# A change to a kernel

A Trainium2 kernel in raw Bass. Each change is traced through the code before it is run; then its result is given, and at the end why.

## The inputs

From the reference program:

~~~python
kernel_name = 'mk_xattn_ffn_d2_seqx_r8_f8cb85'
~~~

The reference program's inputs, by name, type and shape:

~~~text
x: float32 [16, 128, 128]
ctx_1024: float32 [16, 77, 128]
mask_BxSxS2_fk0: float32 [16, 128, 77]
mask_Bx1xSxS2_bf1: bool [16, 1, 128, 77]
L0_xattn_Wq: float32 [128, 128]
L0_xattn_bq: float32 [128]
L0_xattn_Wk: float32 [128, 128]
L0_xattn_bk: float32 [128]
L0_xattn_Wv: float32 [128, 128]
L0_xattn_bv: float32 [128]
L0_ffn_enc_W: float32 [128, 256]
L0_ffn_enc_b: float32 [256]
L0_ffn_s2c_W: float32 [256, 64]
L0_ffn_s2c_b: float32 [64]
L0_ffn_rW1: float32 [64, 64]
L0_ffn_rb1: float32 [64]
L0_ffn_rW2: float32 [64, 8]
L0_ffn_rb2: float32 [8]
L0_ffn_We1: float32 [8, 64, 128]
L0_ffn_be1: float32 [8, 128]
L0_ffn_We2: float32 [8, 128, 64]
L0_ffn_be2: float32 [8, 64]
L0_ffn_c2s_W: float32 [64, 256]
L0_ffn_c2s_b: float32 [256]
L0_ffn_dec_W: float32 [256, 128]
L0_ffn_dec_b: float32 [128]
L0_ffn_ln_g: float32 [128]
L0_ffn_ln_b: float32 [128]
L1_xattn_Wq: float32 [128, 128]
L1_xattn_bq: float32 [128]
L1_xattn_Wk: float32 [128, 128]
L1_xattn_bk: float32 [128]
L1_xattn_Wv: float32 [128, 128]
L1_xattn_bv: float32 [128]
L1_xattn_W0: float32 [128, 128]
L1_xattn_b0: float32 [128]
L1_ffn_Wr: float32 [128, 8]
L1_ffn_W1: float32 [8, 128, 192]
L1_ffn_W2: float32 [8, 192, 128]
L1_ffn_W3: float32 [8, 128, 192]
~~~

## The kernel

This version passes the check below. Parts that the changes do not touch are left out, as marked.

~~~python
from contextlib import ExitStack
import concourse.bass as bass
import numpy as np
from concourse import mybir
from concourse.alu_op_type import AluOpType as ALU
F32 = mybir.dt.float32
BF16 = mybir.dt.bfloat16
F32R = mybir.dt.float32r
ACT = mybir.ActivationFunctionType
AX = mybir.AxisListType
ds = bass.ds
P = 128
B, S, D = 16, 128, 128
SC = 77
TPG = 4
G = B // TPG
N = TPG * S
NH, DH = 16, 8
E = 8
# ... lines 20 to 23 left out
SA = 64
# ... lines 25 to 29 left out
CG = HG * SC
GH_SLOTS = -(-4 * N // CG)
DV = DH + 1
CT = 2 * SA + RB
HIDDEN = -float(2 ** 100)
EPS = 1e-5
NEG_BIG = -1e38
# ... lines 37 to 44 left out
PAIRS = TILE0[-1] // 2
STARTS = [t // 2 for t in TILE0]
RING = 6
# ... lines 48 to 50 left out
KC = 2 * TPG
# ... lines 52 to 54 left out
def xattn_ffn_program(nc, a, out):
    ctx = ExitStack()
    with ctx:
        def sb(name, shape, dt=F32):
            return ctx.enter_context(nc.sbuf_tensor(name, shape, dt))
        def sem(name):
            return ctx.enter_context(nc.semaphore(name))
        def room(*uses):
            size = lambda use: sum(int(np.prod(t[1][1:])) * (2 if t[2:] == (BF16,) else 4) for t in use)
            tensors = []
            for n, use in enumerate(uses):
                with ExitStack() as use_of_room:
# ... lines 67 to 69 left out
                    if keep is ctx and rest:
                        ctx.enter_context(nc.sbuf_tensor(f"rest_{use[0][0]}", [P, rest // 4], F32))
# ... lines 72 to 74 left out
        bres, bsel, bpart, goh1, incl, placed, placed2, t_past, t_skip = room(
# ... lines 76 to 81 left out
        ctxT, zt, y_out = room([("ctxT", [P, B, CT])], [("zt", [P, 2, KC, D]), ("y_out", [P, RING, 2, D])])
# ... lines 83 to 105 left out
        be2_x, be2_p, be2_s, geq, gkey, lg2 = room(
# ... lines 107 to 122 left out
        def col(name, rows=P):
# ... lines 124 to 134 left out
        rank = sb("rank", [P, E])
# ... lines 136 to 158 left out
        hid, xgT = room([("hid", [P, 2, N])], [("xgT", [P, 2, 2 * P])])
        sp2T = spT
        dc, dn, gsp = room([("dc", [P, TPG, D]), ("dn", [P, TPG, D])], [("gsp", [P, B, 96], BF16)])
# ... lines 162 to 167 stand in the diff
        gkx = sb("gkx", [P, 2, B])
        gd = sb("gd", [P, B])
        gw = sb("gw", [P, 2, B])
# ... lines 171 to 173 left out
        reset = sb("reset", [P, E, KC])
# ... lines 175 to 204 left out
        s_banks = ctx.enter_context(nc.psum_tensor("bank", [P, 4, 512], F32))
        bank = [s_banks[:, i, :] for i in range(4)] + \
               [ctx.enter_context(nc.psum_tensor(f"bank{i}", [P, 512], F32)) for i in range(4, 8)]
# ... lines 208 to 249 left out
        ln_shift = sem("ln_shift")
        ln_eps = sem("ln_eps")
        lo_eps = sem("lo_eps")
        ln_rstd = sem("ln_rstd")
        ln_applied = sem("ln_applied")
# ... lines 255 to 278 left out
        oS_done = sem("oS_done")
# ... lines 280 to 284 left out
        gd_done = sem("gd_done")
# ... lines 286 to 296 left out
        lo_rstd = sem("lo_rstd")
        dn_done = sem("dn_done")
        dg_done = sem("dg_done")
# ... lines 300 to 302 left out
        q1_done = sem("q1_done")
# ... lines 304 to 323 left out
        scan_done = sem("scan_done")
# ... lines 325 to 327 left out
        pos_ps = sem("pos_ps")
# ... lines 329 to 332 left out
        c_route = sem("c_route")
# ... lines 334 to 343 left out
        fy_ps = sem("fy_ps")
        y_done = sem("y_done")
# ... lines 346 to 358 left out
        LN_A, LN_B, LN_C, LN_D = 0, G, 2 * G, 3 * G
        block = ctx.enter_context(nc.Block())
        @block.sync
        def _(sp):
# ... lines 363 to 414 left out
            for rows, room_of, k in zip(xd, ROOM, (6, 6)):
                n = room_of * RW // P // k
                sp.dma_start(rows[:, :].rearrange("(p r) d -> p (r d)", p=P).rearrange("p (k n) -> p k n", k=k),
                             xw[:].rearrange("p s i t d -> p (s i t d)")[:, 0:n].unsqueeze(1)
                             .broadcast_to([P, k, n])).then_inc(blank, 16)
# ... lines 420 to 430 left out
            def load_results(g):
                for k in range(RING):
                    sp.wait_ge(st_y[k], 32 * (STARTS[RUN_OF[g] + 1] // RING))
                since(sp, res_done, (g - 1) * KC, 0)
                sp.dma_start(zt[:, g % 2, :, :], zd[KC * P * g:KC * P * (g + 1), :]
                             .rearrange("(p c) d -> p c d", p=P)).then_inc(ld_x[g], 16)
            def store(g):
                sp.wait_ge(res_done, (g + 1) * KC)
                sp.dma_start(out.rearrange("b s d -> s b d")[:, TPG * g:TPG * (g + 1), :],
# ... lines 440 to 447 stand in the diff
            load_results(3)
            store(2)
            store(3)
            sp.wait_ge(stored, 16 * G)
        @block.gpsimd
        def _(pool):
# ... lines 454 to 462 left out
            def ln_scale(n, s, back=G - 1, shifted=0):
                pool.wait_ge(ln_moments, (n + 1) * TPG)
                since(pool, ln_applied, n * TPG, -back * TPG)
                of = slice(s * TPG, (s + 1) * TPG)
                pool.tensor_scalar(var_eps[:, of], mom[:, of, 1], EPS, None, ALU.add).then_inc(ln_eps, 1)
                pool.wait_ge(ln_eps, n + 1)
                pool.tensor_tensor(rstd[:, of], var_eps[:, of], half[:], ALU.pow).then_inc(ln_rstd, 1)
                if shifted:
                    pool.tensor_scalar(shift[:, of], mom[:, of, 0], -1.0, None, ALU.mult).then_inc(ln_shift, 1)
                    pool.wait_ge(ln_rstd, n + 1)
                    pool.wait_ge(ln_shift, 2 * shifted - 1)
                    pool.tensor_tensor(shift[:, of], shift[:, of], rstd[:, of], ALU.mult).then_inc(ln_shift, 1)
# ... lines 475 to 522 left out
            for i, (whole, hi, lo) in enumerate(((flat(r_w1), r_w1_hi[:], r_w1_lo[:]), (we1[:], we1_hi[:], we1_lo[:]))):
                pool.tensor_copy(hi, whole).then_inc(w0_split, 1)
                pool.wait_ge(w0_split, 2 * i + 1)
                pool.tensor_tensor(lo, whole, hi.bitcast(F32), ALU.subtract).then_inc(w0_split, 1)
# ... lines 527 to 535 left out
            def key_block(b):
                pool.tensor_tensor(kblk[:, slot_of_batch(b), :].rearrange("p (h s) -> p h s", h=HG),
                                   k1T[:, b:b + 1, :].broadcast_to([P, HG, SC]),
                                   sel4[:, 2, :].unsqueeze(2).broadcast_to([P, HG, SC]), ALU.mult).then_inc(kb_done, 1)
            def add_bias(g):
                since(pool, x2_done, g, 0)
                pool.tensor_tensor(xb[:].rearrange("p (t d) -> p t d", t=TPG),
                                   x[:, ds(g * N, N)].rearrange("p (t d) -> p t d", t=TPG),
                                   ln_b[:].unsqueeze(1).broadcast_to([P, TPG, D]), ALU.add).then_inc(xb_done, 1)
            def decoded_scale(g):
                pool.wait_ge(lo_moments, (g + 1) * TPG)
                since(pool, x2_done, g, 0)
# ... lines 548 to 553 stand in the diff
            pool.wait_ge(c_route, 3)
            pool.affine_select(out=negtri[:], in_=negtri[:], compare_op=ALU.is_ge, fill=0.0, base=0,
                               pattern=[[-1, P]], channel_multiplier=1).then_inc(c_route, 1)
            pool.memset(reset[:, :, 0], 0.0).then_inc(c_route, 1)
            number = lambda y, pattern: pool.iota(y, pattern, base=0, channel_multiplier=0,
                                                  allow_small_or_imprecise_dtypes=True).then_inc(c_route, 1)
# ... lines 560 to 564 left out
            pool.memset(e_to[:], float(np.e)).then_inc(c_route, 1)
            pool.wait_ge(k1_done, 3)
            pool.wait_ge(c_sel, E + 10)
            for b in range(B - GH_SLOTS):
                key_block(b)
            pool.wait_ge(x1_done, B)
            for g in range(1, G):
                add_bias(g - 1)
                if g >= 2:
# ... lines 574 to 589 stand in the diff
                                   ALU.add).then_inc(xb_done, 1)
            def name_rows(g):
                if g < 2:
# ... lines 593 to 595 left out
                pool.iota(row_ids(slice(g % 2, g % 2 + 1)), [[1, 2], [2, TPG]], base=g * KC * S,
                          channel_multiplier=KC, allow_small_or_imprecise_dtypes=True).then_inc(id_done, 1)
                if g < 2:
                    pool.memset(row_flags(slice(g, g + 1)), 0.0).then_inc(id_done, 1)
            def scatter(g):
                pool.wait_ge(slots_done, g + 1)
                pool.wait_ge(ln_applied, (LN_D + g + 1) * TPG)
# ... lines 603 to 610 left out
            def send_back(p):
                pool.wait_ge(go_done, p + 1)
                pool.wait_ge(y_done, p + 1)
                for i in range(2):
                    pool.indirect_dma_start(zd[:, :], bass.IndirectOffsetOnAxis(ap=go_to[:, p, i:i + 1], axis=0),
                                            y_out[:, p % RING, i, :], None, bounds_check=NOWHERE + 2 * RING * P - 1,
                                            oob_is_err=False).then_inc(st_y[p % RING], 16)
            def odds(h):
                pool.wait_ge(gd_done, 2 * h + 4)
                pool.tensor_tensor(g_odds[:, 8 * h:8 * (h + 1)], e_to[:, 8 * h:8 * (h + 1)], gd[:, 8 * h:8 * (h + 1)],
# ... lines 621 to 630 stand in the diff
            ln_scale(LN_D + 3, 0, 0)
            scatter(2)
            name_rows(3)
# ... lines 634 to 636 left out
            for p in range(3, PAIRS):
# ... lines 638 to 640 left out
        def _(pe):
            mm, tr = nc.tensor.matmul, nc.tensor.transpose
# ... lines 643 to 653 left out
            def ln_transpose(n, bk=7):
# ... lines 655 to 658 left out
                rows = xn if n < LN_D else xw[:, (n - LN_D) % 2, 0, :, 0:D]
# ... lines 660 to 826 left out
            def spikes(g):
                pe.wait_ge(oS_done, g + 1)
                since(pe, sp2_done, g * 2, 0)
                for k in range(2):
                    mm(bank[5 + k][:], c2s_w[:, P * k:P * (k + 1)], oS[:], start=True, stop=True).then_inc(c2s_ps, 1)
# ... lines 832 to 843 left out
            def queries1(g, bk):
                pe.wait_ge(xnT_done, LN_C + g + 1)
                mm(bank[bk][:], w1T[:, 0, :], xnT[:], start=True, stop=True).then_inc(q1_ps, 1)
# ... lines 847 to 892 left out
            def scores1(b):
# ... lines 894 to 899 left out
                for k in range(4):
                    rows = slice(32 * k, 32 * (k + 1))
# ... lines 902 to 957 left out
            def attention1(b, queries=None, logits=None, routed=None):
                j = b % 4
                scores1(b)
                if queries is not None:
                    pe.wait_ge(at1_done, b - 2)
                    ln_transpose(LN_C + queries, 6)
                if logits is not None:
                    pe.wait_ge(at1_done, b - 2)
                    logits1(logits)
                if routed is not None:
                    pe.wait_ge(at1_done, b - 2)
                    positions(routed)
                if b >= 3:
                    heads_T(b - 3, j - 3)
                if b >= 1:
                    weights_T(b - 1, j - 1)
                if queries is not None:
                    queries1(queries, 6)
                if b >= 3:
                    project1(b - 3)
                if queries is not None:
                    pe.wait_ge(q1_done, queries + 1)
                if logits is not None:
                    pe.wait_ge(lg_done, G + logits + 1)
                if routed is not None:
                    pe.wait_ge(pos_read, routed + 1)
                if b >= 2:
                    values1(b - 2, j - 2)
                if b >= 1:
                    last_weights_T(b - 1, j - 1)
            pe.wait_ge(gh_done, G * E)
            experts0(G - 1, E - 2)
            pe.wait_ge(hide_done, 1)
# ... lines 991 to 1006 stand in the diff
                ln_transpose(LN_D + i - 2, 4)
                attention1(4 * i, logits=i - 2)
                attention1(4 * i + 1)
                attention1(4 * i + 2)
                attention1(4 * i + 3, routed=i - 2)
# ... lines 1012 to 1017 left out
            def hidden_pair(p, at, to, done):
                w = f_now[:, p % WRING, :, at:at + H1]
                for i in range(2):
                    mm(to[:, P * i:P * (i + 1)], w[:, i, 0:P], xgT[:, p % 2, P * i:P * (i + 1)],
                       start=True, stop=True, skip_group_check=True)
                for i in range(2):
                    last = mm(to[M0 * i:M0 * (i + 1), 2 * P:3 * P], w[:, i, P:H1],
                              xgT[:, p % 2, P * i:P * (i + 1)], start=True, stop=True, skip_group_check=True)
# ... lines 1026 to 1041 stand in the diff
                    pe.wait_ge(w_done[1], p + 1)
                    since(pe, sil_done, p, 0)
                    hidden_pair(p, 0, bank[1], h1_ps)
                if p + 1 < PAIRS:
                    rows_T(p + 1)
                second()
                if p < PAIRS:
# ... lines 1049 to 1055 stand in the diff
            pe.wait_ge(s1_shifted, 2 * B)
            last_weights_T(L, L % 4, 0)
            heads_T(L - 2, (L - 2) % 4)
            ln_transpose(LN_D + 2, 3)
# ... lines 1060 to 1085 left out
        def _(act_e):
            fn = nc.scalar.activation
# ... lines 1088 to 1091 left out
            for i, name in enumerate(("L0_ffn_rb1", "L0_ffn_s2c_b")):
                act_e.dma_start(vrows[4 + i:5 + i, :].rearrange("o (r m) -> o r m", r=2),
                                v[name].unsqueeze(0).unsqueeze(0).broadcast_to([1, 2, M0])).then_inc(ld_rows, 16)
            act_e.dma_start(vrows[6:6 + E, :], v["L0_ffn_be1"]).then_inc(ld_rows, 16)
            act_e.dma_start(vrows[14:16, :], v["L0_ffn_c2s_b"].rearrange("(k p) -> k p", k=2)).then_inc(ld_rows, 16)
            for i, name in enumerate(("L1_xattn_bq", "L1_xattn_bk", "L1_xattn_bv")):
                act_e.dma_start(vrows[16 + i:17 + i, :], v[name].unsqueeze(0)).then_inc(ld_rows, 16)
            act_e.dma_start(wv0[:], v["L0_xattn_Wv"]).then_inc(ld_w0, 16)
            act_e.dma_start(bv0[:], v["L0_xattn_bv"].unsqueeze(0).broadcast_to([SC, D])).then_inc(ld_w0, 16)
            def ctx_copy(i):
                n = min(6, B - 6 * i)
                act_e.wait_ge(ctxT_lo, i + 1)
                src = bank[(5, 6, 0)[i]][:, 0:n * SC].rearrange("p (b s) -> p b s", s=SC)[:, :, SA:SC]
                nc.scalar.copy(ctxT[:, 6 * i:6 * i + n, 2 * SA:CT].rearrange("p b (r s) -> p b r s", r=E),
                               src.unsqueeze(2).broadcast_to([P, n, E, SB])).then_inc(ctxT_hi, 1)
            def k0_copy(i):
                n = min(6, B - 6 * i)
                act_e.wait_ge(k_ps, i + 1)
                fn(k0T[:, 6 * SC * i:6 * SC * i + n * SC], bank[(3, 4, 2)[i]][:, 0:n * SC], ACT.Identity,
                   bias=col("bk0")).then_inc(k0_done, 1)
            def ln_copy(n, read, count, bk=7):
# ... lines 1113 to 1120 stand in the diff
                    fn(xn[:, t, :], x[:, g * N + t * D:g * N + (t + 1) * D], ACT.Identity, bias=shift[:, i:i + 1],
                       scale=rstd[:, i:i + 1]).then_inc(ln_applied, 1)
            def exp0(g):
                act_e.wait_ge(m0_done, g + 1)
                since(act_e, r0_done, g, 0)
                for t in range(TPG):
                    last = fn(e0[:, t, :], e0[:, t, :], ACT.Exp, bias=m0[:, t:t + 1], accum_out=sum0[:, t:t + 1])
                last.then_inc(e0_done, 1)
            def q0_copy(g):
                act_e.wait_ge(q0_ps, g + 1)
                since(act_e, s0_ps, g, 0)
                fn(q0T[:], bank[1][:], ACT.Identity, bias=bqs[:, 0:1], scale=float(D) ** -0.5).then_inc(q0_done, 1)
            def weights0_copy(g):
                act_e.wait_ge(at0_ps, g + 1)
                since(act_e, o0_ps, g, 0)
                nc.scalar.copy(at0T[:], bank[3][0:SC, :]).then_inc(at0_done, 1)
            ctx_copy(0)
            ln_copy(LN_A, q0_ps, 0)
            ctx_copy(1)
            ctx_copy(2)
            act_e.wait_ge(vc_done, 1)
            k0_copy(0)
            act_e.wait_ge(bqs_done, 2)
# ... lines 1144 to 1156 stand in the diff
                nc.scalar.copy(w1T[:].rearrange("p i d -> p (i d)"), bank[3][:]).then_inc(w1T_done, 1)
            def k1_copies():
                for i in range(3):
                    n = min(6, B - 6 * i)
                    act_e.wait_ge(k_ps, 4 + i)
                    fn(k1T[:, 6 * i:6 * i + n, :].rearrange("p b s -> p (b s)"), bank[(3, 4, 3)[i]][:, 0:n * SC],
                       ACT.Identity, bias=col("bk1")).then_inc(k1_done, 1)
            def v1_copies(i):
# ... lines 1165 to 1168 left out
                for r, rows, done in ((0, slice(0, SA), v1_even), (1, slice(SA, P), v1_odd)):
                    src = of[rows, :].rearrange("p (t c r d) -> p t c r d", t=TPG, r=2, d=DH)
                    nc.scalar.copy(v1a[rows, TPG * i:TPG * (i + 1), :, r, 0:DH], src[:, :, :, r, :]).then_inc(done, 1)
            def sigmoid_enc(g):
                for k in range(2):
                    act_e.wait_ge(enc_ps, 2 * g + k + 1)
                    since(act_e, cont_ps, g, 0)
                    fn(spT[:, k, :], bank[5 + k][:], ACT.Sigmoid, bias=col(f"enc{k}")).then_inc(sp_done, 1)
# ... lines 1177 to 1220 left out
            def sigmoid_c2s(g):
                since(act_e, dec_ps, g, 0)
                for k in range(2):
                    act_e.wait_ge(c2s_ps, g * 2 + k + 1)
                    fn(sp2T[:, k, :], bank[5 + k][:], ACT.Sigmoid, bias=col(f"c2s{k}")).then_inc(sp2_done, 1)
            def sigmoid_dec(g):
                act_e.wait_ge(dec_ps, g + 1)
                since(act_e, dn_done, g * TPG, 0)
                fn(dc[:].rearrange("p t d -> p (t d)"), bank[7][:], ACT.Sigmoid).then_inc(dc_done, 1)
            def query_rows_copy(g, bk):
                ln_copy(LN_C + g, q1_ps if g else enc_ps, g or 2 * G, bk)
            def queries_copy(g, bk):
                act_e.wait_ge(q1_ps, g + 1)
                fn(wideT[:, N * g:N * (g + 1)], bank[bk][:], ACT.Identity, bias=bqs[:, 1:2],
                   scale=float(DH) ** -0.5).then_inc(q1_done, 1)
            for g in range(G):
                for e in range(E):
# ... lines 1238 to 1242 left out
                    if g and e == 4:
                        sigmoid_c2s(g - 1)
                    if g and e == 7:
                        sigmoid_dec(g - 1)
                    if g == G - 1 and e == 2:
                        query_rows_copy(0, 7)
# ... lines 1249 to 1257 stand in the diff
                since(act_e, o1_ps, b, -1)
                for k in range(2):
                    last = nc.scalar.copy(pTa[:, j % 2, 512 * k:512 * (k + 1)], bank[4 + k][:])
                last.then_inc(pTa_done, 1)
            def last_weights_copy(b, j, bk=7):
                act_e.wait_ge(pTb_ps, b + 1)
                nc.scalar.copy(pTb[:, j % 2, :], bank[bk][0:RB, 0:2 * P]).then_inc(pTb_done, 1)
            def heads_copy(b, bk=7):
                act_e.wait_ge(at1T_ps, b + 1)
                since(act_e, y1_ps, b, 0)
                fn(at1T[:], bank[bk][:, 0:P], ACT.Identity, bias=col("bv1")).then_inc(at1T_done, 1)
# ... lines 1269 to 1276 stand in the diff
                else:
                    act_e.wait_ge(blank, 16 * len(CAP))
                for t in range(TPG):
                    fn(xw[:, g % 2, :, t, 0:D],
                       x[:, g * N + t * D:g * N + (t + 1) * D].unsqueeze(1).broadcast_to([P, 2, D]), ACT.Identity,
                       bias=shift[:, t:t + 1], scale=rstd[:, t:t + 1]).then_inc(ln_applied, 1)
            def attention1(b, before=lambda: None, middle=lambda: None, queries=None,
                           after_exp=lambda: None):
                j = b % 4
                before()
                if queries is not None:
                    query_rows_copy(queries, 6)
                if b >= 3:
                    heads_copy(b - 3)
                middle()
                if 1 <= b < B + 1:
                    weights_copy(b - 1, j - 1)
                if queries is not None:
                    queries_copy(queries, 6)
                if b < B:
                    exp1(b, j)
                after_exp()
                if 1 <= b < B + 1:
                    last_weights_copy(b - 1, j - 1)
            def router_copy(g, bk=4):
                ln_copy(LN_D + g, lg_ps, G + g, bk)
            def rows_copy(p):
                act_e.wait_ge(xgT_ps, p + 1)
                since(act_e, h3_ps, p, -1)
                nc.scalar.copy(xgT[:, p % 2, :], bank[0][:, 0:2 * P]).then_inc(xgT_done, 1)
            def silu(p):
                act_e.wait_ge(h1_ps, p + 1)
                since(act_e, act_done, p, -1)
                fn(sil[:, p % 2, :], bank[1][:, 0:3 * P], ACT.Silu).then_inc(sil_done, 1)
# ... lines 1311 to 1317 stand in the diff
                since(act_e, fy_ps, p - WRING, 1)
                e = act_e.value_load(e_tab[0:1, 2 * p + 1:2 * p + 2], min_val=0, max_val=E - 1)
# ... lines 1320 to 1337 stand in the diff
                    attention1(b, after_exp=lambda: rows_apply(2))
                elif b >= 7 and b % 4 == 3:
                    attention1(b, middle=lambda: rows_apply(b // 4 - 1))
                else:
                    attention1(b)
# ... lines 1343 to 1349 left out
            rows_copy(0)
            heads_copy(L - 1)
            heads_copy(L, 3)
            fn(sil[0:1, 1, 0:1], ones128[0:1, 0:1], ACT.Silu)
# ... lines 1354 to 1359 left out
        def _(dve):
# ... lines 1361 to 1378 left out
            def ln_moments_of(n, s, back=G - 1, more=0):
                dve.wait_ge(ln_stats, n * TPG + TPG + more)
                since(dve, ln_applied, n * TPG, -back * TPG)
                aggregates(stats, mom, s * TPG, ln_moments)
            def ln_apply(n, g, s):
                dve.wait_ge(ln_rstd, n + 1)
                dve.wait_ge(ln_moments, (n + 1) * TPG)
                since(dve, xnT_ps, n, 0)
                if n >= LN_D:
                    if g >= 2:
                        dve.wait_ge(scattered[g - 2], 16 * KC)
                    else:
                        dve.wait_ge(blank, 16 * len(CAP))
                for t in range(TPG):
                    i = s * TPG + t
                    from_x = x[:, ds(g * N + t * D, D)]
                    if n < LN_D:
                        to = xn[:, t, :]
                    else:
                        to = xw[:, g % 2, :, t, 0:D]
                        from_x = from_x.unsqueeze(1).broadcast_to([P, 2, D])
                    v.tensor_scalar(to, from_x, mom[:, i, 0:1], rstd[:, ds(i, 1)], ALU.subtract,
                                    ALU.mult).then_inc(ln_applied, 1)
# ... lines 1402 to 1406 left out
            def ctx_copy(i):
                n = min(6, B - 6 * i)
                dve.wait_ge(ctxT_ps, i + 1)
                src = bank[(5, 6, 0)[i]][:, 0:n * SC].rearrange("p (b s) -> p b s", s=SC)[:, :, 0:SA]
# ... lines 1411 to 1523 left out
            def step(n, op):
                op.then_inc(g_step, 1)
                dve.wait_ge(g_step, n)
            def choose(k, i):
                t, n, l = slice(*RUN_TILES[k]), 12 * k + 6 * i, (lg, lg2)[i]
                shape = [P, t.stop - t.start, E]
                wide = lambda y: y[:, i, t].unsqueeze(2).broadcast_to(shape)
# ... lines 1531 to 1542 left out
            def weigh(k):
                t = slice(*RUN_TILES[k])
                for i in range(2):
                    dve.wait_ge(gw_done, 2 * k + i + 1)
                    last = v.tensor_tensor(gwo[:, i, t], goh[:, i, t],
# ... lines 1548 to 1599 left out
            def decoded_apply(g):
                dve.wait_ge(lo_rstd, g + 1)
                dve.wait_ge(lo_moments, (g + 1) * TPG)
                since(dve, dg_done, g, 0)
                for t in range(TPG):
                    v.tensor_scalar(dn[:, t, :], dc[:, t, :], mom2[:, t, 0:1], rstd2[:, t:t + 1],
                                    ALU.subtract, ALU.mult).then_inc(dn_done, 1)
# ... lines 1607 to 1614 left out
            def stats2_of(g, more=0):
                dve.wait_ge(x2_done, g + 1)
                for t in range(TPG):
                    ln_stats_of(g * TPG + t, g * TPG + t)
                ln_moments_of(g + LN_C, g, more=more)
# ... lines 1620 to 1623 left out
            for g in range(G):
                for e in range(E):
# ... lines 1626 to 1638 left out
                    if g >= 2 and e == 1:
                        decoded_apply(g - 2)
# ... lines 1641 to 1643 left out
                        add2(g - 2)
                    if g >= 2 and e == 5:
                        stats2_of(g - 2)
# ... lines 1647 to 1653 stand in the diff
                v.tensor_reduce(mx[:].rearrange("p (g h) -> p g h", g=4), s_heads, AX.X, ALU.max).then_inc(mx_done, 1)
                after_max()
                dve.wait_ge(mx_done, b + 1)
                since(dve, pTb_ps, b, -1)
                for lo, n_s, o in ((0, SA, 0), (SA, SB, CA)):
                    v.tensor_tensor(e1[:, j % 2, o:o + NH * n_s].rearrange("p (g h s) -> p g h s", g=4, s=n_s),
                                    s_heads[:, :, :, lo:lo + n_s],
                                    mx[:].rearrange("p (g h) -> p g h", g=4).unsqueeze(3)
                                    .broadcast_to([P, 4, HG, n_s]), ALU.subtract).then_inc(s1_shifted, 1)
            def normalize1(b, j, bk=6):
# ... lines 1664 to 1669 left out
                v.tensor_tensor(at1[:, j % 2, :, :], o[:, :, 0:DH], rs1[:].unsqueeze(2).broadcast_to([P, NH, DH]),
                                ALU.mult).then_inc(at1_done, 1)
            def add1(b, bk=7):
                dve.wait_ge(y1_ps, b + 1)
                dve.wait_ge(xb_done, G + b // TPG + 1)
                v.tensor_tensor(x[:, ds(b * D, D)], bank[bk][:, P:2 * P], x[:, ds(b * D, D)], ALU.add).then_inc(x3_done, 1)
            def attention1(b, after_max=lambda: None, after_add=lambda: None, last=lambda: None):
                j = b % 4
                shift1(b, j, after_max)
                if b >= 3:
                    add1(b - 3)
                    dve.wait_ge(x3_done, b - 2)
                    ln_stats_of(b - 3, (j - 3) % 4)
                after_add()
                if b >= 2:
                    normalize1(b - 2, j - 2)
                last()
            def logits1_copy(g, bk=6, o=LG1):
                dve.wait_ge(lg_ps, g + (G + 1))
                v.tensor_copy(lg[:, ds(g * TPG, TPG), :],
                              bank[bk][:, o:o + TPG * E].rearrange("p (t e) -> p t e", e=E)).then_inc(lg_done, 1)
# ... lines 1691 to 1730 stand in the diff
                dve.wait_ge(pos_ps, g + 1)
                base = ebase[min(r, 1)][:] if g == RUN_GROUPS[r][0] else counted[:, g - 1, :]
                shape = [P, E, KC]
                v.tensor_tensor(placed[:], bank[bk][:, o:o + E * KC].rearrange("p (e c) -> p e c", e=E),
                                base.unsqueeze(2).broadcast_to(shape), ALU.add).then_inc(r_step, 1)
                v.tensor_tensor(counted[:, g, :], bank[bk][:, o + E * KC:o + E * KC + E], base,
                                ALU.add).then_inc(pos_read, 1)
                dve.wait_ge(r_step, n + 1)
                v.tensor_tensor(placed2[:], placed[:], goh1[:, g], ALU.mult).then_inc(r_step, 1)
                dve.wait_ge(r_step, n + 2)
                v.tensor_reduce(slot_f[:, g, :], placed2[:].rearrange("p e c -> p c e"), AX.X,
                                ALU.add).then_inc(r_step, 1)
                dve.wait_ge(r_step, n + 3)
                v.tensor_copy(slot[:, g, :], slot_f[:, g, :]).then_inc(slots_done, 1)
            def tables(r):
# ... lines 1746 to 1753 left out
                table_step(1, v.tensor_tensor(t_over[:, :, 0:steps],
                                              counted[:, last, :].unsqueeze(2).broadcast_to([P, E, steps]),
                                              t_full[q][:], ALU.is_gt))
                table_step(2, v.tensor_reduce(t_n[:], t_over[:, :, 0:steps], AX.X, ALU.add))
                table_step(3, v.tensor_tensor_scan(t_end[:], ones128[:, 0:E], t_n[:], 0.0, ALU.mult, ALU.add))
                v.tensor_tensor(t_start[:], t_end[:], t_n[:], ALU.subtract).then_inc(t_step, 1)
                table_step(5, v.tensor_tensor(t_past[:, 0:T], t_i[:, 0:T].unsqueeze(2).broadcast_to([1, T, E - 1]),
                                              t_end[0:1, 0:E - 1].unsqueeze(1).broadcast_to([1, T, E - 1]), ALU.is_ge))
                v.tensor_tensor(t_skip[:, 0:T], t_past[:, 0:T],
                                t_n[0:1, 0:E - 1].unsqueeze(1).broadcast_to([1, T, E - 1]), ALU.mult).then_inc(t_step, 1)
                v.tensor_reduce(t_e[:, 0:T], t_past[:, 0:T], AX.X, ALU.add).then_inc(t_step, 1)
                dve.wait_ge(t_step, n + 7)
                v.tensor_reduce(t_from[:, 0:T], t_skip[:, 0:T], AX.X, ALU.add).then_inc(t_step, 1)
                v.scalar_tensor_tensor(out=t_at[:, 0:T], in0=t_e[:, 0:T], scalar=float(CAP[r]), in1=t_row[:, 0:T],
                                       op0=ALU.mult, op1=ALU.add).then_inc(t_step, 1)
                dve.wait_ge(t_step, n + 9)
                table_step(10, v.scalar_tensor_tensor(out=t_to[:, 0:T], in0=t_from[:, 0:T], scalar=-float(P),
# ... lines 1771 to 1787 stand in the diff
                    attention1(b, lambda: slots(i - 2))
                else:
                    attention1(b)
            def gated(p):
# ... lines 1792 to 1794 left out
                v.tensor_tensor(act[:, p % 2, :], bank[4][:, 0:3 * P], sil[:, p % 2, :], ALU.mult).then_inc(act_done, 1)
# ... lines 1796 to 1802 left out
            def targets(p):
                dve.wait_ge(ld_xg[p % XRING], 32 * (p // XRING + 1))
                for i in range(2):
                    row = xg[:, p % XRING, i, :]
                    last = v.scalar_tensor_tensor(out=go_to[:, p, i:i + 1], in0=row[:, D + 1:D + 2],
# ... lines 1808 to 1818 left out
            def combine(g):
                dve.wait_ge(ld_x[g], 32)
                dve.wait_ge(gw_done, 7 + 3 * (g // 2))
                for i in range(2):
                    for t in range(TPG):
                        b = TPG * g + t
                        if i:
                            dve.wait_ge(res_done, KC * g + t + 1)
                        v.scalar_tensor_tensor(out=x[:, b * D:(b + 1) * D], in0=zt[:, g % 2, 2 * t + i, :],
                                               scalar=gw[:, i, b:b + 1], in1=x[:, b * D:(b + 1) * D], op0=ALU.mult,
                                               op1=ALU.add).then_inc(res_done, 1)
            def step(p, extra=lambda: None):
                gated(p)
                targets(p)
                if p + 2 < PAIRS:
                    weights(p + 2)
                extra()
# ... lines 1836 to 1840 left out
            tables(0)
            dve.wait_ge(ld_f1, 16 * N_F1)
            weights(0)
# ... lines 1844 to 1871 stand in the diff
def since(eng, signal, base, k):
    if not (isinstance(base, int) and base + k <= 0):
        eng.wait_ge(signal, base + k)
# ... lines 1875 to 1895 left out
~~~

## The check

Each version is built for the chip and then run in the instruction-level simulator with its race detector on. The run must end, and the outputs must be finite and agree with the reference within bounds. A version can fail by a data race, a semaphore race, a deadlock, NaN or inf, wrong values, a read of memory that it has not written, or a refusal by the build. The simulator fills memory that was never written with NaN and refuses most reads of bytes that still belong to an earlier tile.

## Change 1, to the kernel above

~~~diff
--- before.py
+++ after.py
@@ -162,6 +162,7 @@
         stats2 = sb("stats2", [P, TPG, 6])
         mom2 = sb("mom2", [P, TPG, 2])
         rstd2 = sb("rstd2", [P, TPG])
+        shift2 = sb("shift2", [P, TPG])
         lg = sb("lg", [P, B, E])
         goh = sb("goh", [P, 2, B, E])
         gmx = sb("gmx", [P, 2, B])
@@ -440,8 +441,10 @@
                              x[:, N * g:N * (g + 1)].rearrange("p (b d) -> p b d", d=D)).then_inc(stored, 16)
             for p in range(PAIRS):
                 load_pair(p)
-            load_results(0)
-            load_results(1)
+                if p == PAIRS - 5:
+                    load_results(0)
+                if p == PAIRS - 4:
+                    load_results(1)
             store(0)
             store(1)
             load_results(2)
@@ -548,6 +551,11 @@
                 pool.tensor_scalar(var_eps2[:], mom2[:, :, 1], EPS, None, ALU.add).then_inc(lo_eps, 1)
                 pool.wait_ge(lo_eps, g + 1)
                 pool.tensor_tensor(rstd2[:], var_eps2[:], half[:], ALU.pow).then_inc(lo_rstd, 1)
+                if g == G - 1:
+                    pool.tensor_scalar(shift2[:], mom2[:, :, 0], -1.0, None, ALU.mult).then_inc(lo_eps, 1)
+                    pool.wait_ge(lo_rstd, G)
+                    pool.wait_ge(lo_eps, G + 1)
+                    pool.tensor_tensor(shift2[:], shift2[:], rstd2[:], ALU.mult).then_inc(lo_rstd, 1)
             pool.memset(ones128[:], 1.0).then_inc(c_route, 1)
             pool.memset(negtri[:], -1.0).then_inc(c_route, 1)
             pool.memset(reset[:], 1.0).then_inc(c_route, 1)
@@ -574,16 +582,17 @@
                     ln_scale(LN_C + g - 2, g - 2)
                 decoded_scale(g - 1)
             pool.wait_ge(y_ps, G * E)
+            pool.wait_ge(ln_applied, (LN_C + 2) * TPG)
             for b in range(B - GH_SLOTS, B):
-                if b == B - GH_SLOTS + 4:
-                    ln_scale(LN_C + 2, 2)
+                if b == B - GH_SLOTS + 3:
+                    add_bias(G - 1)
+                    ln_scale(LN_C + 2, 2, shifted=4)
                     decoded_scale(G - 1)
-                    add_bias(G - 1)
                 key_block(b)
             pool.wait_ge(ld_bias, 16 * N_BIAS)
             for g in range(G):
                 if g == G - 1:
-                    ln_scale(LN_C + G - 1, G - 1)
+                    ln_scale(LN_C + G - 1, G - 1, shifted=5)
                 pool.wait_ge(ln_applied, (LN_C + g + 1) * TPG)
                 rows = x[:, ds(g * N, N)].rearrange("p (t d) -> p t d", t=TPG)
                 pool.tensor_tensor(rows, rows, b0_all[:].unsqueeze(1).broadcast_to([P, TPG, D]),
@@ -621,10 +630,10 @@
                                    ALU.pow).then_inc(odds_done, 1)
             name_rows(0)
             name_rows(1)
-            ln_scale(LN_D, 0, 0, G)
-            ln_scale(LN_D + 1, 0, 0, G + 1)
+            ln_scale(LN_D, 0, 0, G + 2)
+            ln_scale(LN_D + 1, 0, 0, G + 3)
             scatter(0)
-            ln_scale(LN_D + 2, 0, 0, G + 2)
+            ln_scale(LN_D + 2, 0, 0, G + 4)
             name_rows(2)
             scatter(1)
             odds(0)
@@ -991,16 +1000,15 @@
             pe.wait_ge(c_ones, 3)
             pe.wait_ge(relu_done, G * E)
             scores1(0)
-            pe.wait_ge(oS_done, G)
+            spikes(G - 1)
             ln_transpose(LN_C + 1, 4)
-            spikes(G - 1)
-            queries1(1, 4)
             decode(G - 1)
             scores1(1)
-            pe.wait_ge(q1_done, 2)
+            queries1(1, 6)
             pe.wait_ge(dc_done, G)
             weights_T(0, 0)
             last_weights_T(0, 0)
+            pe.wait_ge(q1_done, 2)
             for b in range(2, 8):
                 attention1(b, {3: 2, 6: 3}.get(b))
             for i in range(2, G):
@@ -1026,16 +1034,19 @@
                 last.then_inc(done, 1)
             def results_pair(p):
                 pe.wait_ge(act_done, p + 1)
-                since(pe, y_done, p, 0)
+                since(pe, y_done, p if p < PAIRS - 1 else p - 1, 0)
+                to = (bank[2][:, 0:D], bank[3][:, 0:D]) if p < PAIRS - 1 else (bank[5][:, 0:D], bank[5][:, D:2 * D])
                 for i in range(2):
-                    mm(bank[2 + i][:, 0:D], act[:, p % 2, P * i:P * (i + 1)],
+                    mm(to[i], act[:, p % 2, P * i:P * (i + 1)],
                        f_now[:, p % WRING, i, W2_AT:W2_AT + D], start=True, stop=False, skip_group_check=True)
                 for i in range(2):
                     rows = slice(M0 * i, M0 * (i + 1))
-                    last = mm(bank[2 + i][:, 0:D], act[rows, p % 2, 2 * P:3 * P],
+                    last = mm(to[i], act[rows, p % 2, 2 * P:3 * P],
                               f_now[rows, p % WRING, i, W2_END:FW], start=False, stop=True, skip_group_check=True)
                 last.then_inc(fy_ps, 1)
             def step(p, second=lambda: None, third=lambda: None):
+                if p == PAIRS - 1:
+                    results_pair(p - 1)
                 if p < PAIRS:
                     pe.wait_ge(xgT_done, p + 1)
                     pe.wait_ge(w_done[0], p + 1)
@@ -1049,7 +1060,7 @@
                     since(pe, act_done, p, 0)
                     hidden_pair(p, W3_AT, bank[4], h3_ps)
                 third()
-                if p >= 1:
+                if p >= 1 and p != PAIRS - 1:
                     results_pair(p - 1)
             L = B - 1
             weights_T(L, L % 4)
@@ -1113,8 +1124,8 @@
                 act_e.wait_ge(xnT_ps, n + 1)
                 since(act_e, read, count, 0)
                 nc.scalar.copy(xnT[:], bank[bk][:]).then_inc(xnT_done, 1)
-            def ln_apply(n, g, s):
-                act_e.wait_ge(ln_shift, 2 * n)
+            def ln_apply(n, g, s, shifted):
+                act_e.wait_ge(ln_shift, 2 * shifted)
                 act_e.wait_ge(xnT_ps, n)
                 for t in range(TPG):
                     i = s * TPG + t
@@ -1144,13 +1155,13 @@
             q0_copy(0)
             k0_copy(1)
             k0_copy(2)
-            ln_apply(LN_A + 1, 1, 1)
+            ln_apply(LN_A + 1, 1, 1, 1)
             for k in range(1, G):
                 ln_copy(LN_A + k, q0_ps, k)
                 exp0(k - 1)
                 q0_copy(k)
                 if k + 1 < G:
-                    ln_apply(LN_A + k + 1, k + 1, k + 1)
+                    ln_apply(LN_A + k + 1, k + 1, k + 1, k + 1)
                 weights0_copy(k - 1)
             def w1_copy():
                 act_e.wait_ge(w1T_ps, 1)
@@ -1249,9 +1260,8 @@
                     if g == G - 1 and e == 5:
                         queries_copy(0, 7)
             mixed(G - 1)
+            sigmoid_c2s(G - 1)
             query_rows_copy(1, 4)
-            sigmoid_c2s(G - 1)
-            queries_copy(1, 4)
             sigmoid_dec(G - 1)
             def weights_copy(b, j):
                 act_e.wait_ge(pTa_ps, b + 1)
@@ -1269,8 +1279,14 @@
             def exp1(b, j):
                 act_e.wait_ge(s1_shifted, b * 2 + 2)
                 fn(e1[:, j % 2, :], e1[:, j % 2, :], ACT.Exp).then_inc(e1_done, 1)
+            def last_decoded():
+                act_e.wait_ge(lo_rstd, G + 1)
+                act_e.wait_ge(dg_done, G - 1)
+                for t in range(TPG):
+                    fn(dn[:, t, :], dc[:, t, :], ACT.Identity, bias=shift2[:, t:t + 1],
+                       scale=rstd2[:, t:t + 1]).then_inc(dn_done, 1)
             def rows_apply(g):
-                act_e.wait_ge(ln_shift, 2 * (G + g))
+                act_e.wait_ge(ln_shift, 2 * (G + 2 + g))
                 act_e.wait_ge(xnT_ps, LN_D + g)
                 if g >= 2:
                     act_e.wait_ge(scattered[g - 2], 16 * KC)
@@ -1311,7 +1327,8 @@
             def results(p):
                 act_e.wait_ge(fy_ps, p + 1)
                 since(act_e, st_y[p % RING], 32 * (p // RING), 0)
-                nc.scalar.copy(y_out[:, p % RING, :, :], s_banks[:, 2:4, 0:D]).then_inc(y_done, 1)
+                src = s_banks[:, 2:4, 0:D] if p < PAIRS - 1 else bank[5][:, 0:2 * D].rearrange("p (i d) -> p i d", i=2)
+                nc.scalar.copy(y_out[:, p % RING, :, :], src).then_inc(y_done, 1)
             def weights(p):
                 if p in STARTS:
                     act_e.wait_ge(tab_done, STARTS.index(p) + 1)
@@ -1320,18 +1337,31 @@
                 nc.scalar.copy(f_now[:, p % WRING, 1, :],
                                f_w[:].rearrange("p e n -> p (e n)")[:, ds(e * FW, FW)]).then_inc(w_done[1], 1)
             def step(p, second=lambda: None):
+                if p == 0:
+                    rows_copy(p + 1)
+                if p == PAIRS - 1:
+                    results(p - 1)
                 if p < PAIRS:
                     silu(p)
-                if p + 1 < PAIRS:
+                if 0 < p < PAIRS - 1:
                     rows_copy(p + 1)
                 second()
-                if p >= 1:
+                if p >= 1 and p != PAIRS - 1:
                     results(p - 1)
                 if p + 2 < PAIRS:
                     weights(p + 2)
             for b in range(B):
                 if b in (3, 6):
                     attention1(b, queries=b // 3 + 1)
+                elif b == 0:
+                    attention1(b, after_exp=lambda: queries_copy(1, 6))
+                elif b == 2:
+                    attention1(b)
+                    ln_apply(LN_C + 2, 2, 2, 4)
+                    last_decoded()
+                elif b == 5:
+                    attention1(b)
+                    ln_apply(LN_C + 3, 3, 3, 5)
                 elif b >= 8 and b % 4 == 0:
                     attention1(b, lambda: router_copy(b // 4 - 2))
                 elif b == B - 1:
@@ -1647,7 +1677,6 @@
                     if g == G - 1 and e == 0:
                         ln_apply(LN_C, 0, 0)
             ln_apply(LN_C + 1, 1, 1)
-            decoded_apply(G - 2)
             def shift1(b, j, after_max):
                 dve.wait_ge(s1_ps, b + 1)
                 since(dve, s1_shifted, b * 2, 0)
@@ -1691,40 +1720,54 @@
             def add_decoded(g):
                 decoded_gain(g)
                 add2(g)
-            def third_group():
+            def third_sum():
+                decoded_apply(G - 2)
                 add_decoded(G - 2)
+            def third_stats():
                 stats2_of(G - 2)
                 decoded_moments(G - 1)
-            def third_rows():
-                ln_apply(LN_C + 2, 2, 2)
-                decoded_apply(G - 1)
             ROUTE = 14
             def routing_step(n, op):
                 op.then_inc(r_step, 1)
                 dve.wait_ge(r_step, n)
-            def choose1(g, i):
+            def choice(g, i):
                 t, n, l = slice(TPG * g, TPG * (g + 1)), ROUTE * g + 6 * i, (lg, lg2)[i]
-                shape = [P, TPG, E]
-                wide = lambda y: y[:, i, t].unsqueeze(2).broadcast_to(shape)
+                wide = lambda y: y[:, i, t].unsqueeze(2).broadcast_to([P, TPG, E])
                 hot = goh1[:, g].rearrange("p e c -> p c e")[:, TPG * i:TPG * (i + 1), :]
+                return t, n, l[:, t], wide, hot
+            def highest(g, i):
+                t, n, l, wide, hot = choice(g, i)
                 if i == 0:
                     dve.wait_ge(lg_done, G + g + 1)
-                routing_step(n + 1, v.tensor_reduce(gmx[:, i, t], l[:, t], AX.X, ALU.max))
-                routing_step(n + 2, v.tensor_tensor(geq[:, i, t], l[:, t], wide(gmx), ALU.is_equal))
+                routing_step(n + 1, v.tensor_reduce(gmx[:, i, t], l, AX.X, ALU.max))
+                routing_step(n + 2, v.tensor_tensor(geq[:, i, t], l, wide(gmx), ALU.is_equal))
+            def lowest_of(g, i):
+                t, n, l, wide, hot = choice(g, i)
                 routing_step(n + 3, v.tensor_tensor(gkey[:, i, t], geq[:, i, t],
-                                                    rank[:].unsqueeze(1).broadcast_to(shape), ALU.mult))
+                                                    rank[:].unsqueeze(1).broadcast_to([P, TPG, E]), ALU.mult))
                 routing_step(n + 4, v.tensor_reduce(gkx[:, i, t], gkey[:, i, t], AX.X, ALU.max))
                 routing_step(n + 5, v.tensor_tensor(hot, gkey[:, i, t], wide(gkx), ALU.is_equal))
-                if i == 0:
-                    routing_step(n + 6, v.scalar_tensor_tensor(out=lg2[:, t], in0=hot, scalar=NEG_BIG, in1=lg[:, t],
-                                                               op0=ALU.mult, op1=ALU.add))
-                else:
-                    v.tensor_tensor(gd[:, t], gmx[:, 1, t], gmx[:, 0, t], ALU.subtract).then_inc(gd_done, 1)
-                    dve.wait_ge(c_route, 11)
-                    since(dve, pos_ps, g, 0)
-                    v.tensor_tensor_scan(incl[:], reset[:].rearrange("p e c -> p (e c)"),
-                                         goh1[:, g].rearrange("p e c -> p (e c)"), 0.0, ALU.mult,
-                                         ALU.add).then_inc(scan_done, 1)
+            def without_first(g):
+                t, n, l, wide, hot = choice(g, 0)
+                routing_step(n + 6, v.scalar_tensor_tensor(out=lg2[:, t], in0=hot, scalar=NEG_BIG, in1=l,
+                                                           op0=ALU.mult, op1=ALU.add))
+            def counts(g):
+                t = slice(TPG * g, TPG * (g + 1))
+                v.tensor_tensor(gd[:, t], gmx[:, 1, t], gmx[:, 0, t], ALU.subtract).then_inc(gd_done, 1)
+                dve.wait_ge(c_route, 11)
+                since(dve, pos_ps, g, 0)
+                v.tensor_tensor_scan(incl[:], reset[:].rearrange("p e c -> p (e c)"),
+                                     goh1[:, g].rearrange("p e c -> p (e c)"), 0.0, ALU.mult,
+                                     ALU.add).then_inc(scan_done, 1)
+            def choose_early(g):
+                highest(g, 0)
+                lowest_of(g, 0)
+            def choose_next(g):
+                without_first(g)
+                highest(g, 1)
+            def choose_late(g):
+                lowest_of(g, 1)
+                counts(g)
             def slots(g, bk=6, o=LG1 + TPG * E):
                 n = ROUTE * g + 11
                 r = RUN_OF[g]
@@ -1771,17 +1814,19 @@
                                                       in1=t_at[:, 0:T], op0=ALU.mult, op1=ALU.add))
                 table_step(11, v.tensor_copy(e_tab[:, at], t_e[:, 0:T]))
                 v.tensor_copy(row_tab[:, at], t_to[:, 0:T]).then_inc(tab_done, 1)
-            attention1(0, after_add=third_group)
-            attention1(1, after_add=third_rows)
-            attention1(2, after_add=lambda: add_decoded(G - 1))
-            attention1(3, after_add=lambda: stats2_of(G - 1, 1))
-            attention1(4, after_add=lambda: ln_apply(LN_C + G - 1, G - 1, G - 1))
+            attention1(0, after_add=third_sum)
+            attention1(1, after_add=third_stats)
+            attention1(2)
+            attention1(3, after_add=lambda: add_decoded(G - 1))
+            attention1(4, after_add=lambda: stats2_of(G - 1, 2))
             for b in range(5, B):
                 i, j = divmod(b, 4)
                 if j == 0 and i >= 2:
-                    attention1(b, lambda: logits1_copy(i - 2), last=lambda: choose1(i - 2, 0))
+                    attention1(b, lambda: logits1_copy(i - 2), last=lambda: choose_early(i - 2))
                 elif j == 1 and i >= 2:
-                    attention1(b, last=lambda: choose1(i - 2, 1))
+                    attention1(b, last=lambda: choose_next(i - 2))
+                elif j == 2 and i >= 2:
+                    attention1(b, after_add=lambda: ln_moments_of(i + (LN_D - 1), 0, 0), last=lambda: choose_late(i - 2))
                 elif j == 2 and i >= 1:
                     attention1(b, after_add=lambda: ln_moments_of(i + (LN_D - 1), 0, 0))
                 elif j == 3 and i >= 2:
@@ -1844,28 +1889,32 @@
             normalize1(L - 1, (L - 1) % 4)
             finish(L - 2)
             logits1_copy(2, 2, 0)
-            choose1(2, 0)
+            choose_early(2)
             normalize1(L, L % 4, 1)
             finish(L - 1)
-            choose1(2, 1)
+            choose_next(2)
+            choose_late(2)
             finish(L, 3)
             ln_moments_of(LN_D + G - 1, 0, 0)
             slots(2, 2, 0)
             weights(1)
             def logits_and_first():
                 logits1_copy(G - 1, 5, 0)
-                choose1(G - 1, 0)
+                choose_early(G - 1)
             step(0, lambda: ln_apply(LN_D + G - 1, G - 1, 0))
             step(1, logits_and_first)
-            step(2, lambda: choose1(G - 1, 1))
+            def second_choices():
+                choose_next(G - 1)
+                choose_late(G - 1)
+            step(2, second_choices)
             step(3, lambda: slots(G - 1, 6, 0))
             step(4, lambda: tables(1))
             for p in range(5, PAIRS):
                 step(p)
                 if p == 9:
                     gates1(0)
-                if p >= PAIRS - 2:
-                    combine(p - PAIRS + 2)
+                if p in (PAIRS - 5, PAIRS - 4):
+                    combine(p - PAIRS + 5)
             gates1(1)
             combine(2)
             combine(3)
~~~

### Trace

1. The hunks, in order.
 - New SBUF tensor `shift2` [P, 4].
 - Sync: `load_results(0)` and `load_results(1)` move inside the `load_pair` loop, at p = PAIRS-5 and PAIRS-4 (`st_y`, `res_done`, `ld_x`, `zt`).
 - Pool: `decoded_scale(3)` also makes `shift2` (`lo_eps`, `lo_rstd`). `add_bias(3)` moves earlier. `ln_scale` for LN_C+2 and LN_C+3 becomes shifted 4 and 5, and the LN_D ones become 6, 7, 8.
 - PE: `spikes(3)` precedes the transpose, `queries1(1)` moves from bank 4 to 6, and the `q1_done` wait moves down.
 - PE: `results_pair` of the last pair writes both its outputs to bank 5. `results_pair(PAIRS-2)` goes before the last hidden pair.
 - ACT: it takes over two `ln_apply` calls and the last decoded apply, with a new `step` order and a `results` source in bank 5.
 - DVE: decoded work and routing are split over other blocks, and `combine(0)` and `combine(1)` run at PAIRS-5 and PAIRS-4.

2. Are the shift counts right? LN_A uses shifted 1 to 3, so `ln_shift` is 6. Shifted 4 raises it to 7, waits for `2 * shifted - 1` = 7, then reaches 8. `ln_apply(LN_C + 2, 2, 2, 4)` waits for 8. Shifted 5 gives 10. `rows_apply(0)` waits for 2*(4+2+0) = 12, which is shifted 6. The counts agree.

3. Is `shift2` written before it is read, and are its counters sound? In `decoded_scale(3)`, `lo_eps` reaches 4 and then 5. Pool waits `lo_rstd` 4 and `lo_eps` 5 before the in-place multiply, which raises `lo_rstd` to 5. ACT waits `lo_rstd, G + 1` = 5. Both the bias and the scale are complete by then.

4. Can `last_decoded` overwrite `dn` while `decoded_gain(2)` still uses it? ACT waits `dg_done` 3. It also waits `ln_shift` 8 earlier, which follows moments made after `dve.wait_ge(x2_done, g + 1)` with g = 2. Thus `add2(2)` is complete. The body of `decoded_gain` is left out, but this ordering covers either form of it.

5. Does the new early section form a cycle?
 - `sigmoid_dec(3)` waits `dn_done` 12, from `decoded_apply(2)` in DVE attention1(0), behind `shift1(0)`. That needs `s1_ps` 1 from `scores1(0)`, which PE issues before decode.
 - Pool's `ln_scale(LN_C + 2)` needs the moments of DVE attention1(1), whose `shift1(1)` needs `scores1(1)`, issued after `decode(3)`.
 - ACT reaches `ln_apply(LN_C + 2)` after attention1(2). PE attention1(3) transposes it.
 - DVE attention1(3) first needs `xb_done` 5 for `add1(0)`. Pool reaches that after its last key blocks, with nothing newer than DVE attention1(1) required. No cycle appears.

6. Is `more` = 2 correct for `stats2_of(3, 2)`? It runs in attention1(4), after `ln_stats_of(0)` at b = 3 and `ln_stats_of(1)` at b = 4. Two extra increments are outstanding, so 2 is right.

7. Is bank 6 free for `queries1(1, 6)`? `spikes(3)` wrote banks 5 and 6, and `sigmoid_c2s(3)` reads them. `decode(3)` lies between and consumes `sp2T`; its lines are left out. ACT issues `sigmoid_c2s(3)` before `query_rows_copy(1, 4)`, and `queries1` waits `xnT_done` for that copy, whose engine is in-order. `values1(0)` comes after the `q1_done` 2 wait.

8. Routing split: `highest` uses steps 1 and 2, `lowest_of` 3 to 5, `without_first` 6. With i = 1 the offsets are 7 to 11, and `slots` starts at 11. `counts` at j = 2 precedes `slots` at j = 3. The sequence is preserved.

9. Does moving the result loads block the ring? Take `load_results(0)` after `load_pair(PAIRS-5)`. It needs run 0's pairs sent back. `load_results(1)` waits `res_done` 8, from `combine(0)` after DVE step PAIRS-5. That step's h3 follows `rows_T(PAIRS-4)`, whose load was issued just before `load_results(1)`. The order works if run 0 ends by then. `STARTS` values are left out.

10. Last-pair order: `results_pair(PAIRS-2)` waits `act_done` PAIRS-1, from DVE step PAIRS-2. ACT's `results(PAIRS-2)` precedes `silu(PAIRS-1)` and waits only for that result. ACT's step 0 `rows_copy(1)` needs `rows_T(1)`, which PE issues before its first h1 matmuls. No hang.

11. What do the last pair's matmuls do in bank 5? Now `to` is `(bank[5][:, 0:D], bank[5][:, D:2 * D])`, both inside one 2 KiB bank over all 128 partitions. Run by hand:
 - i = 0, `start=True, stop=False`: clears the bank's written bits, writes columns 0 to 127, sets their bits.
 - i = 1, `start=True`: clears the bits of the whole bank again, then writes columns 128 to 255 and sets theirs.
 - i = 0, `start=False`: the bits of columns 0 to 127 are clear, so it overwrites the first partial sum.
 - i = 1, `start=False`: the bits are set, so it adds correctly.
 The Trainium skill's PSUM page states this: a first-matmul flag clears bits over the bank and written quadrants, and two groups open there at once lose the first one's sum with no error. `skip_group_check=True` silences the group check. Before, banks 2 and 3 kept the groups apart.

12. Is the loss visible? ACT copies bank 5 to `y_out`, and `send_back` scatters it by `go_to`. Rows of tile 2*(PAIRS-1) then carry only the 64-row tail product. If that tile holds no tokens, the damage stays hidden. `TILE0` is left out, so occupancy cannot be read off.

13. Weighing: semaphore counts and orders close, with some dependence on omitted tile constants. The one definite arithmetic fault is the lost partial sum in bank 5. The values stay finite, and it shows if the last pair's first tile is occupied. The forecast is wrong values, with a real chance that padding hides the fault.

Verdict before the run: it gives wrong values (chance of passing: 35 in 100).

### Result

The version failed with a data race.

~~~text
PsumBankConflict: PSUM bank conflict (core 0): PE WRITE(bank5) and the earlier PE WRITE(bank5) both use PSUM bank 5, partitions 0-31, and nothing orders them: the earlier instruction is PE instruction #1271 and engine PE is only synchronized with PE instructions through #1268. PSUM collision: two Tensor Engine matmuls from different row tiles (stationary operands at SBUF partitions 0 and 64, tiling mode 64x128) write the same PSUM bank quadrant (partitions 0-127 and 0-127) without ordering. The PE array runs different row tiles of one tiling mode concurrently; on trn2 this is NRT error 1004 (PSUM_COLLISION) at 4 or more fp32 columns per matmul and silently wrong sums at 1-2 columns.
Prior Instruction I-3389 :  PE Matmult out=[dt.float32@bank5_set:[[512, 128], [1, 128]]] in=[dt.float32@f_now_set+3072:[[3840, 64], [1, 128]], dt.float32@act_set+640:[[768, 64], [1, 128]]] start_tensor_calc=False stop_tensor_calc=True tile_size=(64, 128) tile_position=(0, 0) 
Current Instruction I-3390 :  PE Matmult out=[dt.float32@bank5_set+128:[[512, 128], [1, 128]]] in=[dt.float32@f_now_set+249472:[[3840, 64], [1, 128]], dt.float32@act_set+49792:[[768, 64], [1, 128]]] start_tensor_calc=False stop_tensor_calc=True tile_size=(64, 128) tile_position=(64, 0)  update:S[fy_ps]++1
~~~

## Trying a fix

The message names two matmuls of the last pair, I-3389 and I-3390. They are the tail products: `act[rows, ...]` starts at partition 0 for i = 0 and at 64 for i = 1, two row tiles of mode 64x128, both writing `bank5`. Queue order alone does not separate them. The new `to = (bank[2][:, 0:D], ...)` line set this off by pointing both tails into bank 5; banks 2 and 3 kept them apart. Step 11 found another fault of that placement, the second `start=True` clearing the first group's bits. The repair can use two banks, neither waiting for `y_done` PAIRS. Banks 0 and 1 are finished by then: `xgT_done` covers the row copy, and `act_done` likely covers the silu read. Both lie in `s_banks`, so one copy still serves.

~~~diff
--- before.py
+++ after.py
@@ -1036,5 +1036,5 @@
                 pe.wait_ge(act_done, p + 1)
                 since(pe, y_done, p if p < PAIRS - 1 else p - 1, 0)
-                to = (bank[2][:, 0:D], bank[3][:, 0:D]) if p < PAIRS - 1 else (bank[5][:, 0:D], bank[5][:, D:2 * D])
+                to = (bank[2][:, 0:D], bank[3][:, 0:D]) if p < PAIRS - 1 else (bank[0][:, 0:D], bank[1][:, 0:D])
                 for i in range(2):
                     mm(to[i], act[:, p % 2, P * i:P * (i + 1)],
@@ -1328,5 +1328,5 @@
                 act_e.wait_ge(fy_ps, p + 1)
                 since(act_e, st_y[p % RING], 32 * (p // RING), 0)
-                src = s_banks[:, 2:4, 0:D] if p < PAIRS - 1 else bank[5][:, 0:2 * D].rearrange("p (i d) -> p i d", i=2)
+                src = s_banks[:, 2:4, 0:D] if p < PAIRS - 1 else s_banks[:, 0:2, 0:D]
                 nc.scalar.copy(y_out[:, p % RING, :, :], src).then_inc(y_done, 1)
             def weights(p):
~~~

Each tail and each accumulation group now has a bank of its own, so both the collision and the lost sum of step 11 close. The new risk is reuse of banks 0 and 1 while ACT still reads them. `xgT_done` PAIRS is waited for directly, while the silu read is covered through `act_done` PAIRS and a wait in a left-out part of `gated`. No count changes. A second fault in the late result loads could still show. Chance of passing: 85 in 100.

The patched version passed the check.

The run confirms that separate banks for the last pair's two outputs remove the conflict; it was not run on a chip. This cures the fault, adds no wait and keeps the change's order and its weaker wait for the last pair's results. The "`y_done` PAIRS" named before the patch is wrong: before the change `since(pe, y_done, p, 0)` asked for PAIRS-1, now PAIRS-2. That `act_done` covers the silu read rests on left-out lines of `gated`.

## Why change 1 failed

The deciding rule is in the message and in the Trainium skill's PSUM page: different row tiles of one tiling mode run concurrently and may not write one bank and quadrant at the same time, even at disjoint columns. Before the change, `bank[2 + i][:, 0:D]` gave each row tile its own bank. A chip would be harmed: at 128 columns per matmul, page and message give error 1004. This kernel on a chip: not run.

The trace in hindsight. Step 11 stopped at the right lines and bank, but ran the four matmuls strictly one after another: "the bits are set, so it adds correctly". It never asked which rows of the array the two tail matmuls use. The printed `act[rows, p % 2, 2 * P:3 * P]` with `slice(M0 * i, M0 * (i + 1))` shows that their operands start at different partitions. The step used the PSUM page's rule on written bits but not its rule on two TensorE writes from different row tiles.

Step 13 then ranked a value fault first and said that padding might hide it. The collision does not depend on whether the last tile is occupied.

Two smaller statements are also false, and neither caused the failure. Step 9 says that `load_results(1)` waits for `res_done` 8. The base `(g - 1) * KC` is 0 for g = 1, so `since` makes no wait there; `load_results(2)` is the first that waits for 8. Step 10 says that `results(PAIRS-2)` waits only for its result, but it also waits for `st_y[p % RING]` to reach `32 * (p // RING)` when that count is above 0.

The lost partial sum in step 11 is a real second fault by the PSUM page's rule on written bits. No run showed its effect on the output, since the check stopped at the collision. The patched version does not have it, because each group has its own bank.

To carry over. When a change moves matmul outputs into one PSUM bank, compare the start partitions of the operands: matmuls from different row tiles of one tiling mode that write the same quadrant of the bank need separate banks or an ordering such as a wait between them, even at disjoint columns. Check separately whether two open groups then share the bank's written bits.
